# Pacing the zero-fill of the expert input, and unrolling the last output combine so it fetches with slot numbers straight from SBUF

A Trainium2 kernel in raw Bass, reviewed for correctness before it was run.

## The reference

~~~python
import numpy as np
import jax
import jax.numpy as jnp
def _softmax(x, axis=-1):
    return jax.nn.softmax(x, axis=axis)
def _gelu(x):
    return jax.nn.gelu(x, approximate=True)
def _silu(x):
    return jax.nn.silu(x)
def _sigmoid(x):
    return jax.nn.sigmoid(x)
def _layernorm(x, axis=-1, eps=1e-05):
    m = jnp.mean(x, axis=axis, keepdims=True)
    v = jnp.var(x, axis=axis, keepdims=True)
    return (x - m) / jnp.sqrt(v + eps)
def _scatter_add(tgt, idx, src, axis=0):
    return tgt.at[idx].add(src)
def _segment_sum(src, seg, n):
    return jax.ops.segment_sum(src, seg, n)
kernel_name = 'mk_gnn_ffn_d1_gnn_r8_43dfc2'
def setup_inputs(seed: int=0):
    np.random.seed(seed)
    _w = jnp.asarray
    def _rec_inputs():
        import jax
        import jax.numpy as jnp
        _gk = jax.random.key(seed)
        x = -0.0002117 + 1 * jax.random.normal(jax.random.fold_in(_gk, 1), (12500, 256), jnp.float32)
        _s = jax.random.randint(jax.random.fold_in(_gk, 2), (100000,), 0, 12500, jnp.int32)
        _d = jax.random.randint(jax.random.fold_in(_gk, 3), (100000,), 0, 12500, jnp.int32)
        _loop = jnp.arange(12500, dtype=jnp.int32)
        src = jnp.concatenate([_s, _d, _loop])
        dst = jnp.concatenate([_d, _s, _loop])
        _o = jnp.argsort(dst, stable=True)
        src = src[_o]
        dst = dst[_o]
        edge_weight = jax.random.uniform(jax.random.fold_in(_gk, 12), (212500,), jnp.float32, 0.0, 1)
        return (x, src, dst, edge_weight)
    x, src, dst, edge_weight = _rec_inputs()
    def _L0_gnn_setup():
        import jax, jax.numpy as jnp
        import numpy as np
        N_NODES = 12500
        N_EDGES = 400000
        IN_F = 256
        OUT_F = 256
        key = jax.random.key(seed)
        k1, k2, k3, k4, k5, k6 = jax.random.split(key, 6)
        H = jax.random.normal(k1, (N_NODES, IN_F), dtype=jnp.float32)
        row = jax.random.randint(k2, (N_EDGES,), 0, N_NODES)
        col = jax.random.randint(k3, (N_EDGES,), 0, N_NODES)
        edge_index = jnp.stack([row, col], axis=0)
        edge_vals = jax.random.uniform(k4, (N_EDGES,), dtype=jnp.float32)
        stdv = 1.0 / np.sqrt(OUT_F)
        W = jax.random.uniform(k5, (IN_F, OUT_F), dtype=jnp.float32, minval=-stdv, maxval=stdv)
        b = jax.random.uniform(k6, (OUT_F,), dtype=jnp.float32, minval=-stdv, maxval=stdv)
        return {'H': H, 'edge_index': edge_index, 'edge_vals': edge_vals, 'W': W, 'b': b}
    _L0_gnn_all = _L0_gnn_setup()
    _L0_gnn_in = {k: v for k, v in _L0_gnn_all.items() if k in ('W', 'b')}
    del _L0_gnn_all
    def _L0_ffn_setup():
        import jax, jax.numpy as jnp
        import numpy as np
        E = 8
        K = 2
        D = 256
        H = 512
        DOUT = 256
        EPS = 1e-05
        key = jax.random.key(seed)
        ks = jax.random.split(key, 9)
        s = 0.02
        return {'x': jax.random.normal(ks[0], (4, 1024, D), jnp.float32), 'gamma': 1.0 + 0.05 * jax.random.normal(ks[1], (D,), jnp.float32), 'beta': 0.05 * jax.random.normal(ks[2], (D,), jnp.float32), 'Wr': 0.01 * jax.random.normal(ks[3], (D, E), jnp.float32), 'br': jnp.zeros((E,), jnp.float32), 'W1': s * jax.random.normal(ks[4], (E, D, H), jnp.float32), 'b1': s * jax.random.normal(ks[5], (E, H), jnp.float32), 'W2': s * jax.random.normal(ks[6], (E, H, DOUT), jnp.float32), 'b2': s * jax.random.normal(ks[7], (E, DOUT), jnp.float32)}
    _L0_ffn_all = _L0_ffn_setup()
    _L0_ffn_in = {k: v for k, v in _L0_ffn_all.items() if k in ('gamma', 'beta', 'Wr', 'br', 'W1', 'b1', 'W2', 'b2')}
    del _L0_ffn_all
    return {'x': x, 'src': src, 'dst': dst, 'edge_weight': edge_weight, 'L0_gnn_W': _L0_gnn_in['W'], 'L0_gnn_b': _L0_gnn_in['b'], 'L0_ffn_gamma': _L0_ffn_in['gamma'], 'L0_ffn_beta': _L0_ffn_in['beta'], 'L0_ffn_Wr': _L0_ffn_in['Wr'], 'L0_ffn_br': _L0_ffn_in['br'], 'L0_ffn_W1': _L0_ffn_in['W1'], 'L0_ffn_b1': _L0_ffn_in['b1'], 'L0_ffn_W2': _L0_ffn_in['W2'], 'L0_ffn_b2': _L0_ffn_in['b2']}
def reference(x, src, dst, edge_weight, L0_gnn_W, L0_gnn_b, L0_ffn_gamma, L0_ffn_beta, L0_ffn_Wr, L0_ffn_br, L0_ffn_W1, L0_ffn_b1, L0_ffn_W2, L0_ffn_b2):
    import jax
    import jax.numpy as jnp
    def _L0_gnn_ref(H, edge_index, edge_vals, W, b):
        import jax, jax.numpy as jnp
        import numpy as np
        N_NODES = 12500
        N_EDGES = 400000
        IN_F = 256
        OUT_F = 256
        HW = H @ W
        row, col = (edge_index[0], edge_index[1])
        msgs = edge_vals[:, None] * HW[col]
        AHW = jax.ops.segment_sum(msgs, row, num_segments=N_NODES)
        return AHW + b
    def _L0_ffn_ref(x, gamma, beta, Wr, br, W1, b1, W2, b2):
        import jax, jax.numpy as jnp
        import numpy as np
        E = 8
        K = 2
        D = 256
        H = 512
        DOUT = 256
        EPS = 1e-05
        mu = jnp.mean(x, axis=-1, keepdims=True)
        var = jnp.mean(jnp.square(x - mu), axis=-1, keepdims=True)
        xn = (x - mu) * jax.lax.rsqrt(var + EPS) * gamma + beta
        logits = jnp.einsum('bsd,de->bse', xn, Wr) + br
        top_vals, top_idx = jax.lax.top_k(logits, K)
        w = jax.nn.softmax(top_vals, axis=-1)
        w_full = jnp.einsum('bsk,bske->bse', w, jax.nn.one_hot(top_idx, E, dtype=w.dtype))
        y = jnp.zeros(x.shape[:-1] + (DOUT,), x.dtype)
        for e in range(E):
            h = jax.nn.gelu(jnp.einsum('bsd,dh->bsh', xn, W1[e]) + b1[e], approximate=False)
            y_e = jnp.einsum('bsh,hd->bsd', h, W2[e]) + b2[e]
            y = y + y_e * w_full[..., e, None]
        return y
    edge_index = jnp.stack([src, dst])
    x = x + _L0_gnn_ref(_layernorm(x, axis=-1), edge_index, edge_weight, L0_gnn_W, L0_gnn_b)
    x = x + _L0_ffn_ref(_layernorm(x, axis=-1)[None], L0_ffn_gamma, L0_ffn_beta, L0_ffn_Wr, L0_ffn_br, L0_ffn_W1, L0_ffn_b1, L0_ffn_W2, L0_ffn_b2)[0]
    return x
_drawn_inputs = setup_inputs
def setup_inputs(seed=0):
    import zlib
    import numpy as np
    out = dict(_drawn_inputs(seed))
    spreads = {'L0_ffn_br': (0.0, 0.1)}
    factors = {'L0_ffn_gamma': 8.0, 'L0_ffn_beta': 8.0, 'L0_ffn_b1': 8.0, 'L0_ffn_b2': 7.197}
    for name, (base, spread) in spreads.items():
        noise = np.random.default_rng([zlib.crc32(name.encode()), seed]).standard_normal(out[name].shape)
        drawn = base * np.exp(spread * noise) if base else spread * noise
        out[name] = jnp.asarray(drawn.astype(out[name].dtype))
    for name, factor in factors.items():
        out[name] = (out[name] * factor).astype(out[name].dtype)
    return out
~~~

## The kernel before

This version passed the check below.

Parts that the change does not touch are left out, as marked.

~~~python
import itertools
import concourse.bass as bass
from concourse import mybir
from contextlib import ExitStack
f32 = mybir.dt.float32
bf16 = mybir.dt.bfloat16
i32 = mybir.dt.int32
ALU = mybir.AluOpType
ACT = mybir.ActivationFunctionType
AX = mybir.AxisListType
class Steps:
    def __init__(self, engine, semaphore):
        self.engine, self.semaphore = engine, semaphore
        self.before, self.base, self.n = 0, 0, 0
    def __call__(self, instruction, held=None):
        self.n += 1
        instruction.then_inc(self.semaphore, 1)
        self.engine.wait_ge(self.semaphore, self.base + self.n)
        if held is not None:
            self.engine.sem_inc(held, 1)
    def enter(self, i, first, per_round):
        self.before, self.base, self.n, self.per_round = self.before + self.n, 0, 0, per_round
        self.base = (i - first) * per_round + self.before
    def leave(self, rounds):
        assert self.n == self.per_round, (self.n, self.per_round)
        self.before, self.base, self.n = self.before + rounds * self.per_round, 0, 0
# ... lines 27 to 32 left out
def _prod(shape):
# ... lines 34 to 36 left out
    return n
def carve(region, parts):
    at, views = 0, []
    for shape, dt in parts:
# ... lines 41 to 53 left out
def gnn_moe(nc, x, src, dst, edge_weight, gnn_W, gnn_b, gamma, beta, Wr, br, W1, b1_cols, W2, b2, out):
    P = 128
    N, D = x.shape
    E_EDGES = src.shape[0]
    NE, _, H = W1.shape
    KD, KH = D // P, H // P
    EPS = 1e-5
    TILES = ceil_div(N, P)
    PAIRS = TILES // 2
    LAST = N - (TILES - 1) * P
    R0, T0 = 125, 4
    ROUNDS0 = N // (R0 * T0)
    COLS = E_EDGES // P
    TAIL = E_EDGES - COLS * P
    BC = 20
    BLOCKS = ceil_div(COLS + 1, BC)
    EC = (BLOCKS + 1) * BC
    assert BLOCKS % 2 == 0 and 0 < TAIL < P
    NOBUCKET = 127
    W_ = BC + 2
    SL = 64
    CPT = 19
    CAP = CPT * P
    PAGES = CAP // SL
    PACK = 1 << 14
    GT = 256
    PARTS = [(0, 18), (18, 38), (38, PAIRS)]
# ... lines 81 to 83 left out
    LATER = 3
    FFN_STEPS = [(PARTS[0][1] + LATER, PARTS[1][1] + 1, 2), (PARTS[1][1] + LATER, PAIRS, 4)]
    LEFT = 20
    SLOW = 2
    NG = [(b - a) * m for a, b, m in FFN_STEPS] + [ceil_div(groups_of(*PARTS[2]), 2) * 2]
# ... lines 89 to 94 left out
    GROUPS = sum(NG)
    SLOTS = GROUPS * GT
    MAXT = max(2 * (b - a) for a, b in PARTS)
    ctx = ExitStack()
    with ctx:
        def sb(name, shape, dt=f32):
            return ctx.enter_context(nc.sbuf_tensor(name, shape, dt))
        def sem(name):
            return ctx.enter_context(nc.semaphore(name))
        def sem2(name):
            return [sem(f"{name}{s}") for s in range(2)]
        features = nc.dram_tensor("features", [N + 1, D], f32, kind="Internal").ap()
        sums = nc.dram_tensor("sums", [(NOBUCKET + 1) * P, D], f32, kind="Internal").ap()
        pages = nc.dram_tensor("pages", [TILES * PAGES, SL * 2], f32, kind="Internal").ap()
        tokens = nc.dram_tensor("tokens", [TILES * P, D], f32, kind="Internal").ap()
        residual = nc.dram_tensor("residual", [TILES * P, D], f32, kind="Internal").ap()
        expert_in = nc.dram_tensor("expert_in", [SLOTS, D], f32, kind="Internal").ap()
        expert_out = nc.dram_tensor("expert_out", [SLOTS, D], f32, kind="Internal").ap()
# ... lines 113 to 128 left out
        ARENA = 42800
        U = sb("U", [P, ARENA])
        ps = ctx.enter_context(nc.psum_tensor("ps", [P, 8, 512], f32))
# ... lines 132 to 164 left out
        KM = 2 * MAXT
# ... lines 166 to 173 left out
        AGG, TOKT, LOGIT, XT, HB, YB = 0, 2, 3, 4, 5, 7
# ... lines 175 to 191 left out
        s_gathered, s_x_ld, s_res_st, s_tok_st = map(sem2, "s_gathered s_x_ld s_res_st s_tok_st".split())
        s_rhist, s_rprefix, s_gap, s_exp, s_routed = map(sem, "s_rhist s_rprefix s_gap s_exp s_routed".split())
        s_exp_zero = sem("s_exp_zero")
        s_tok_ld, s_sent = sem2("s_tok_ld"), sem2("s_sent")
        s_xT_ps, s_xT, s_h_ps, s_h, s_y_ps, s_y = map(sem, "s_xT_ps s_xT s_h_ps s_h s_y_ps s_y".split())
        s_ld1, s_ld2, s_y_st = map(sem2, "s_ld1 s_ld2 s_y_st".split())
        s_fetch_ld, s_fetched, s_out_st = map(sem2, "s_fetch_ld s_fetched s_out_st".split())
        s_out = sem("s_out")
        def hold(engine, semaphore, value):
            engine.wait_ge(semaphore, value)
            engine.sem_inc(s_held, 1)
# ... lines 203 to 207 left out
        tok_tiles = tokens.rearrange("(t p) d -> p t d", p=P)
        res_tiles = residual.rearrange("(t p) d -> p t d", p=P)
        in_rows = expert_in.rearrange("(g p) d -> p g d", p=P)
        out_rows = expert_out.rearrange("(g p) d -> p g d", p=P)
        W1_e = W1.rearrange("e (k p) h -> p (e k) h", p=P)
        W2_e = W2.rearrange("e (k p) d -> p (e k) d", p=P)
        RUNS = [(0, 1, 0, 0, None), (1, PARTS[0][1] + 1, 0, 0, 0), (PARTS[0][1] + 1, FFN_STEPS[0][0], 0, 0, None),
                (FFN_STEPS[0][0], FFN_STEPS[0][0] + 1, 2, 0, None),
                (FFN_STEPS[0][0] + 1, FFN_STEPS[0][1], 2, 2, 1),
                *((p, p + 1, 4, 2 * (FFN_STEPS[0][1] - FFN_STEPS[0][0]) + 4 * (p - FFN_STEPS[0][1]), None)
                  for p in range(FFN_STEPS[0][1], FFN_STEPS[1][0])),
                (FFN_STEPS[1][0], PAIRS - SLOW, 4, G0[1], None),
                *((p, p + 1, 2, G0[2] - LEFT - 2 * (PAIRS - p), None) for p in range(PAIRS - SLOW, PAIRS))]
        MIXED = NG[2] // 2
        LEFT0 = G0[2] - LEFT
        EARLY, COUNT_AT, ROUTED_AT = 3, 6, 7
        DONE = PARTS[1][1] - 2 * MIXED
        assert 2 < DONE <= PARTS[0][1] and DONE % 2 == 0
        def run_steps(engine, body, routed=None, own=None, per_step=None, begin=None):
            for a, b, m, g0, part in RUNS:
# ... lines 228 to 231 left out
                elif b > a:
                    with engine.Fori(a, b) as p:
                        if own is not None:
                            own.enter(p, a, per_step)
                        body(p, [(p - a) * m + g0 + k for k in range(m)])
                    if own is not None:
                        own.leave(b - a)
                if part is not None and routed is not None:
                    routed(part)
        def is_first(p):
            return isinstance(p, int) and p == 0
        def is_last(p):
            return isinstance(p, int) and p == PAIRS - 1
        def overflowed(engine):
            engine.wait_ge(s_flag, 1)
# ... lines 247 to 249 left out
        def _(sp):
            sp.wait_ge(s_zero, 1)
            for raw, arr in ((src_raw, src), (dst_raw, dst), (w_raw, edge_weight)):
                sp.dma_start(raw[:, 0:COLS], arr[0:COLS * P].rearrange("(p c) -> p c", p=P)).then_inc(s_edge_ld, 16)
                sp.dma_start(raw[0:TAIL, COLS:COLS + 1],
                             arr[COLS * P:E_EDGES].rearrange("(p c) -> p c", c=1)).then_inc(s_edge_ld, 16)
            sp.dma_start(Wg[:, :, :], gnn_W.rearrange("(k p) n -> p k n", p=P)).then_inc(s_const_ld, 16)
            sp.dma_start(Wr_sb[:, :, :], Wr.rearrange("(k p) n -> p k n", p=P)).then_inc(s_const_ld, 16)
            for k, row in enumerate((gnn_b, gamma, beta)):
                sp.dma_start(rows[:, k, :], row.partition_broadcast(P)).then_inc(s_const_ld, 16)
            sp.dma_start(br_row[:, :], br.partition_broadcast(P)).then_inc(s_const_ld, 16)
            for q in range(PAGES // 2):
                rows_q = TILES * 2
                sp.dma_start(pages[q * rows_q:q * rows_q + 112, :], zeros[0:112, 0:2 * SL]).then_inc(s_cleared, 16)
                sp.dma_start(pages[q * rows_q + 112:(q + 1) * rows_q, :], zeros[0:rows_q - 112, 0:2 * SL]).then_inc(s_cleared, 16)
            sp.dma_start(features[0:1, :], zeros[0:1, :]).then_inc(s_cleared, 16)
            def load_round0(i, first):
                if not first:
                    sp.wait_ge(s_xn0, i)
                sp.dma_start(xin, x_rounds[:, bass.ds(i * T0, T0), :]).then_inc(s_xin, 16)
            load_round0(0, True)
            with sp.Fori(1, ROUNDS0) as i:
                load_round0(i, False)
            with sp.Fori(0, GROUPS // 2) as i:
                sp.dma_start(in_rows[:, bass.ds(i * 4, 4), :],
                             zeros[:, None, :].broadcast_to([P, 4, D])).then_inc(s_exp_zero, 16)
            for s in range(2):
                sp.wait_ge(s_page_st[s], 16 * (BLOCKS // 2 + (s == 0)))
            sp.wait_ge(s_hw_st, 16 * ROUNDS0)
            TQ = TILES // 2
            for q in range(2):
                sp.dma_start(rec.rearrange("p (t c) f -> p t (c f)", t=TILES)[:, q * TQ:(q + 1) * TQ, :],
                             page_words[:, q * TQ:(q + 1) * TQ, :]).then_inc(s_rec_ld, 16)
            with sp.If(overflowed(sp) > 0):
                for z in range(0, NOBUCKET + 1, 4):
                    sp.dma_start(sums.rearrange("(t p) d -> p t d", p=P)[:, z:z + 4, :],
                                 zeros[:, None, :].broadcast_to([P, 4, D])).then_inc(s_sums_zero, 16)
                sp.wait_ge(s_column_st, 16 * (COLS + 1))
                sp.dma_start(features[1:N + 1, :], sums[0:N, :]).then_inc(s_sums_copied, 16)
            def load_up(g, h):
                new = sp.value_load(group_new[0:1, bass.ds(g, 1)], min_val=0, max_val=1)
                if not (isinstance(g, int) and g < 2):
                    hold(sp, s_h, (g - 1) * KH)
                sp.dma_start(xs[:, 2 * h:2 * h + 2, :], in_rows[:, bass.ds(g * 2, 2), :]).then_inc(s_ld1[h], 16)
                with sp.If(new > 0):
                    e = sp.value_load(group_ids[0:1, bass.ds(g, 1)], min_val=0, max_val=NE - 1)
# ... lines 296 to 299 left out
            def load_down(g, h):
                new = sp.value_load(group_new[0:1, bass.ds(g, 1)], min_val=0, max_val=1)
                if not (isinstance(g, int) and g < 2):
                    hold(sp, s_y, g - 1)
                with sp.If(new > 0):
                    e = sp.value_load(group_ids[0:1, bass.ds(g, 1)], min_val=0, max_val=NE - 1)
# ... lines 306 to 309 left out
            def store_pair(p, first):
                sp.wait_ge(s_tok, p + 1)
                sp.dma_start(res_tiles[:, bass.ds(p * 2, 2), :], xpair[:, 0:2, :]).then_inc(s_res_st[0], 16)
                sp.dma_start(tok_tiles[:, bass.ds(p * 2, 2), :], tok[:, 0:2, :]).then_inc(s_tok_st[0], 16)
            def sp_step(p, groups):
# ... lines 315 to 340 left out
            def load_dispatch(j, h, first):
                if not first:
                    sp.wait_ge(s_sent[h], (j - h) * 32)
                sp.dma_start(tok_ring[:, 2 * h:2 * h + 2, :], tok_tiles[:, bass.ds(j * 2, 2), :]).then_inc(s_tok_ld[h], 16)
                sp.dma_start(slot_st[h][:, :, :], slot[:, bass.ds(j * 2, 2), :]).then_inc(s_tok_ld[h], 16)
            def dispatch(part):
                a, b = PARTS[part]
                sp.wait_ge(s_routed, part + 1)
                sp.wait_ge(s_tok_st[0], b * 16)
                load_dispatch(a, 0, part == 0)
                load_dispatch(a + 1, 1, part == 0)
                if part == 0:
                    with sp.Fori(a // 2 + 1, b // 2) as i:
                        load_dispatch(i * 2, 0, False)
                        load_dispatch(i * 2 + 1, 1, False)
            def sp_step_sending(p, groups):
                a, b = PARTS[1]
                pairs = list(range(a + 2, b))
                for k, g in enumerate(groups):
# ... lines 360 to 366 left out
            def sp_any_step(p, groups):
                if isinstance(p, int) and p == FFN_STEPS[1][0] - 1:
                    sp_step_sending(p, groups)
                else:
                    sp_step_all(p, groups)
            def tokens_sent(p):
                for part in range(2):
                    if p == FFN_STEPS[part][0]:
                        for s in range(2):
                            sp.wait_ge(s_sent[s], 64 * PARTS[part][1] // 2)
            run_steps(sp, sp_any_step, dispatch, begin=tokens_sent)
            def load_final(j, h, first):
                if not first:
                    hold(sp, s_out, j - 1)
                    sp.wait_ge(s_out_st[h], (j - h) * 8)
                sp.dma_start(out_ring[:, 2 * h:2 * h + 2, :], res_tiles[:, bass.ds(j * 2, 2), :]).then_inc(s_fetch_ld[h], 16)
                sp.dma_start(slot_ft[h][:, :, :], slot[:, bass.ds(j * 2, 2), :]).then_inc(s_fetch_ld[h], 16)
            def store_final(j, h):
                sp.wait_ge(s_out, j + 1)
                sp.dma_start(out_tiles[:, bass.ds(j * 2, 2), :], out_ring[:, 2 * h:2 * h + 2, :]).then_inc(s_out_st[h], 16)
            def load_left(n):
                load_up(LEFT0 + n, n % 2)
                load_down(LEFT0 + n, n % 2)
            load_left(0)
            load_left(1)
            store_pair(PAIRS - 1, False)
            a, b = PARTS[2]
            pairs = iter(range(a, b))
            load_final(0, 0, True)
            load_final(1, 1, True)
            for n in range(2, LEFT):
                load_left(n)
                if n - 2 < DONE:
                    store_final(n - 2, n % 2)
                if n < DONE:
                    load_final(n, n % 2, False)
                if n >= ROUTED_AT:
                    if n == ROUTED_AT:
                        sp.wait_ge(s_routed, 3)
                        sp.wait_ge(s_tok_st[0], b * 16)
                    for j in itertools.islice(pairs, 1):
                        load_dispatch(j, (j - a) % 2, False)
            assert next(pairs, None) is None
            for s in range(2):
                sp.wait_ge(s_sent[s], 64 * (ceil_div(PAIRS, 2) if s == 0 else PAIRS // 2))
            g2 = G0[2]
            def load_group(g, h):
                load_up(g, h)
                load_down(g, h)
            def sp_round(i, last):
                for h in range(2):
                    store_final(i * 2 + (DONE + h - 2), h)
                    if not last:
                        load_up(i * 2 + (g2 + 2 + h), h)
                    load_final(i * 2 + (DONE + h), h, False)
                    if not last:
                        load_down(i * 2 + (g2 + 2 + h), h)
            load_group(g2, 0)
            load_group(g2 + 1, 1)
            load_final(DONE, 0, False)
            load_final(DONE + 1, 1, False)
            load_group(g2 + 2, 0)
            load_group(g2 + 3, 1)
            with sp.Fori(1, MIXED - 1) as i:
                sp_round(i, False)
            sp_round(MIXED - 1, True)
            with sp.Fori(PARTS[1][1] // 2, PAIRS // 2) as i:
                for h in range(2):
                    store_final(i * 2 + (h - 2), h)
                    load_final(i * 2 + h, h, False)
            store_final(PAIRS - 3, 0)
            load_final(PAIRS - 1, 0, False)
            store_final(PAIRS - 2, 1)
            sp.wait_ge(s_out, PAIRS)
            sp.dma_start(out[(TILES - 2) * P:(TILES - 1) * P, :], out_ring[:, 0, :]).then_inc(s_out_st[0], 16)
            sp.dma_start(out[(TILES - 1) * P:N, :], out_ring[0:LAST, 1, :]).then_inc(s_out_st[0], 16)
            sp.wait_ge(s_out_st[0], 16 * (PAIRS // 2 + 2))
            sp.wait_ge(s_out_st[1], 16 * (PAIRS // 2))
        @block.gpsimd
        def _(pool):
            q = nc.gpsimd
            own = Steps(pool, s_pool)
            q.memset(ident[:, :], 0.0)
            q.memset(ones[:, :], 1.0)
            q.iota(page_last[:, :], pattern=[[0, 1]], base=PAGES - 1, channel_multiplier=PAGES, allow_small_or_imprecise_dtypes=True)
            own(q.iota(iota_row[:, :], pattern=[[1, P]], base=0, channel_multiplier=0, allow_small_or_imprecise_dtypes=True))
            q.affine_select(out=ident[:, :], in_=ident[:, :], compare_op=ALU.not_equal, fill=1.0,
                            base=0, pattern=[[-1, P]], channel_multiplier=1)
            q.affine_select(out=real_row[:, :], in_=ones[:, 0:1], compare_op=ALU.is_gt, fill=0.0,
                            base=LAST, pattern=[[0, 1]], channel_multiplier=-1)
            q.memset(kept[:, :], 0.0)
            q.memset(st[:, 0:4], 0.0)
            q.memset(st[:, 5:8], 0.0)
# ... lines 460 to 465 left out
            def weights(k, s, first):
                hold(pool, s_slot_of, k + 1)
                if not first:
                    hold(pool, s_main, k - 1)
                q.tensor_tensor(M[s][:, :, 1:2 * SL:2], at_slot[s].rearrange("p a c -> p c a"), edge_f[s][:, :, 1:2].broadcast_to([P, BC, SL]),
                                ALU.mult).then_inc(s_m2, 1)
            T = TILES
            def list_pages(k, s, first):
                hold(pool, s_lists, k + 1)
                if not first:
                    hold(pool, s_page_st[s], (k - s) * 8)
                ls = lists[s][0:T, :]
                pairs = ls[:, 0:2 * SL].rearrange("p (a f) -> p a f", f=2)
# ... lines 479 to 488 left out
                own(q.tensor_tensor(page[s][0:T, :], kept[0:T, :], part_page[0:T, :], ALU.add), s_held)
                if not (first and s == 0):
                    hold(pool, s_page_st[1 - s], (k + s) * 8 if s == 0 else (k + 1) * 8)
                q.indirect_dma_start(out=pages[:, :], out_offset=bass.IndirectOffsetOnAxis(ap=page_row[s][0:T, 0:1], axis=0),
                                     in_=page[s][0:T, :], in_offset=None, compute_op=ALU.bypass).then_inc(s_page_st[s], 16)
                q.tensor_tensor(number, number, full, ALU.add)
                own(q.tensor_scalar(kept[0:T, :], page[s][0:T, :], still, None, ALU.mult), s_held)
# ... lines 496 to 499 left out
            SP_ = 6
# ... lines 501 to 505 left out
            list_pages(1, 1, True)
            with pool.Fori(1, BLOCKS // 2 - 1) as i:
                own.enter(i, 1, 2 * SP_)
                weights(i * 2 + 1, 1, False)
                list_pages(i * 2, 0, False)
                weights(i * 2 + 2, 0, False)
                list_pages(i * 2 + 1, 1, False)
            own.leave(BLOCKS // 2 - 2)
            weights(BLOCKS - 1, 1, False)
            list_pages(BLOCKS - 2, 0, False)
            list_pages(BLOCKS - 1, 1, False)
            pool.wait_ge(s_page_st[0], 16 * (BLOCKS // 2))
            pool.wait_ge(s_page_st[1], 16 * (BLOCKS // 2))
            own(q.tensor_scalar(page_row[0][0:T, :], st[0:T, 4:5], page_last[0:T, :], None, ALU.min))
            q.indirect_dma_start(out=pages[:, :], out_offset=bass.IndirectOffsetOnAxis(ap=page_row[0][0:T, 0:1], axis=0),
                                 in_=kept[0:T, :], in_offset=None, compute_op=ALU.bypass).then_inc(s_page_st[0], 16)
            over = st[0:T, 6:8]
            q.tensor_scalar(over[:, 0:1], st[0:T, 5:6], float(SL), None, ALU.is_gt)
            q.tensor_scalar(over[:, 1:2], st[0:T, 4:5], page_last[0:T, :], None, ALU.is_gt).then_inc(s_over, 1)
            pool.wait_ge(s_hw_st, 16 * ROUNDS0)
            def column(c, first):
                hold(pool, s_column, c + 1)
                q.indirect_dma_start(out=c_feat[:, :], out_offset=None, in_=features[:, :],
                                     in_offset=bass.IndirectOffsetOnAxis(ap=c_dst[:, 0:1], axis=0),
                                     compute_op=ALU.bypass).then_inc(s_feat_ld, 16)
                q.indirect_dma_start(out=c_sum[:, :], out_offset=None, in_=sums[:, :],
                                     in_offset=bass.IndirectOffsetOnAxis(ap=c_src[:, 0:1], axis=0),
                                     compute_op=ALU.bypass).then_inc(s_sum_ld, 16)
                hold(pool, s_column_sum, c + 1)
                q.indirect_dma_start(out=sums[:, :], out_offset=bass.IndirectOffsetOnAxis(ap=c_src[:, 0:1], axis=0),
                                     in_=c_sum[:, :], in_offset=None, compute_op=ALU.bypass).then_inc(s_column_st, 16)
            with pool.If(overflowed(pool) > 0):
                q.iota(c_word[:, :], pattern=[[P, TILES]], base=1, channel_multiplier=PACK + 1).then_inc(s_sum_words, 1)
                pool.wait_ge(s_sums_zero, 16 * (NOBUCKET + 1) // 4)
                column(0, True)
                with pool.Fori(1, COLS + 1) as c:
                    column(c, False)
                pool.wait_ge(s_sums_copied, 16)
            def gather_tile(p, s):
                if not is_first(p):
                    hold(pool, s_agg, p * 2 + (s - 1))
                hold(pool, s_staged, p * 2 + (s + 1))
                for c in range(CPT):
                    q.indirect_dma_start(
                        out=gathered[:, s * CPT + c, :], out_offset=None, in_=features[:, :],
                        in_offset=bass.IndirectOffsetOnAxis(ap=idx[s][:, c:c + 1], axis=0),
                        compute_op=ALU.bypass).then_inc(s_gathered[s], 16)
            def gather_pair(p):
                gather_tile(p, 0)
                gather_tile(p, 1)
            def send(j, h, last):
                hold(pool, s_tok_ld[h], (j + (2 - h)) * 16)
                for t in range(2):
                    parts = LAST if last and t == 1 else P
                    for k in range(2):
                        q.indirect_dma_start(
                            out=expert_in[:, :],
                            out_offset=bass.IndirectOffsetOnAxis(ap=slot_st[h][0:parts, t, k:k + 1], axis=0),
                            in_=tok_ring[0:parts, 2 * h + t, :], in_offset=None,
                            compute_op=ALU.bypass).then_inc(s_sent[h], 16)
            def send_part(part):
                a, b = PARTS[part]
                with pool.Fori(0, (b - a) // 2) as i:
                    send(i * 2 + a, 0, False)
                    send(i * 2 + (a + 1), 1, False)
                if (b - a) % 2:
                    send(b - 1, 0, b == PAIRS)
            def gather_run(a, b):
                if a == 0:
                    gather_pair(0)
                    a = 1
                with pool.Fori(a, b) as p:
                    gather_pair(p)
            gather_run(0, PARTS[0][1] + 2)
            pool.wait_ge(s_exp_zero, 16 * (GROUPS // 2))
            send_part(0)
            gather_run(PARTS[0][1] + 2, FFN_STEPS[1][0])
            send_part(1)
            gather_run(FFN_STEPS[1][0], PAIRS)
            def fetch(j, h, first, last, answers):
                if not first:
                    hold(pool, s_out, j - 1)
                hold(pool, s_fetch_ld[h], (j + (2 - h)) * 16)
                for t in range(2):
                    parts = LAST if last and t == 1 else P
                    for k in range(2):
                        q.indirect_dma_start(
                            out=y_ring[0:parts, 4 * h + 2 * t + k, :], out_offset=None, in_=answers,
                            in_offset=bass.IndirectOffsetOnAxis(ap=slot_ft[h][0:parts, t, k:k + 1], axis=0),
                            compute_op=ALU.bypass).then_inc(s_fetched[h], 16)
            for s in range(2):
                pool.wait_ge(s_y_st[s], 16 * (G0[1] // 2))
            for j in range(DONE):
                fetch(j, j % 2, j < 2, False, expert_out[0:G0[1] * GT, :])
            send_part(2)
            for s in range(2):
                pool.wait_ge(s_y_st[s], 16 * (G0[2] // 2))
            earlier = expert_out[0:G0[2] * GT, :]
            with pool.Fori(DONE // 2, PARTS[1][1] // 2) as i:
                fetch(i * 2, 0, False, False, earlier)
                fetch(i * 2 + 1, 1, False, False, earlier)
            for s in range(2):
                pool.wait_ge(s_y_st[s], 16 * (GROUPS // 2))
            with pool.Fori(PARTS[1][1] // 2, PAIRS // 2) as i:
                fetch(i * 2, 0, False, False, expert_out[:, :])
                fetch(i * 2 + 1, 1, False, False, expert_out[:, :])
            fetch(PAIRS - 1, 0, False, True, expert_out[:, :])
        @block.vector
        def _(dve):
            v = nc.vector
            step = Steps(dve, s_dve)
            v.memset(src_raw[:, COLS:COLS + 1], NOBUCKET * P)
            v.memset(dst_raw[:, COLS:COLS + 1], 0)
            v.memset(zeros[:, :], 0.0)
            v.memset(eps[:, :], EPS)
            v.memset(w_raw[:, COLS:COLS + 1], 0.0).then_inc(s_zero, 1)
            v.memset(small0[:, :], 0.0)
            v.memset(small[:, :], 0.0)
            v.memset(seen[:, :], 0)
            for s in range(2):
                v.memset(oh[s][:, :, 0:2], 0.0)
            v.memset(hi[:, COLS:EC], float(NOBUCKET))
            v.memset(fields[:, COLS:EC, :], 0.0)
            step(v.memset(reset[:, :], 1.0))
            step(v.memset(reset.rearrange("p (b c) -> p b c", c=W_)[:, :, 0:2], 0.0))
            dve.wait_ge(s_edge_ld, 16 * 6)
            src_hi = ohf_a.rearrange("p a b -> p (a b)").bitcast(i32)[:, 0:COLS + 1]
            src_lo = ohf_b.rearrange("p a b -> p (a b)").bitcast(i32)[:, 0:COLS + 1]
# ... lines 634 to 695 left out
            SA, SN = 11, 2
# ... lines 697 to 811 left out
            SD = 8
            def dve_step(p, groups):
# ... lines 814 to 817 left out
                if not is_first(p):
                    norms(p - 1, isinstance(p, int) and p == 1)
                experts(groups[:m], 0)
                if not is_last(p):
# ... lines 822 to 825 left out
            def route(part, beside=lambda: None):
                a, b = PARTS[part]
                t0, nt = 2 * a, 2 * (b - a)
                kt = 2 * nt
                dve.wait_ge(s_logit, b)
                L = logits[:, t0:t0 + nt, :]
# ... lines 832 to 849 left out
                beside()
                if b == PAIRS:
                    for k in range(2):
                        z = oh12[:, (k + 1) * nt - 1, :]
# ... lines 854 to 876 left out
                step(v.tensor_tensor(rd3[:, :, 0], ps[:, LOGIT, P:P + NE], first_, ALU.add))
                step(v.tensor_tensor_scan(rc_, rr, rd, 0.0, ALU.mult, ALU.add))
                step(v.tensor_tensor(rc3[:, :, 1:ww], rc3[:, :, 1:ww], rd3[:, :, 1:ww], ALU.mult))
                beside()
                rank_f = eq.rearrange("p a b -> p (a b)")[:, 0:kt]
                step(v.tensor_reduce(rank_f, rc3[:, :, 1:ww].rearrange("p e t -> p t e"), AX.X, ALU.add))
                step(v.tensor_copy(slot[:, t0:t0 + nt, :].rearrange("p t k -> p k t"), rank_f.rearrange("p (k t) -> p k t", k=2)))
                ng = NG[part]
                ge = rcum.rearrange("p e t -> p (e t)")[0:1, 0:NE * ng].rearrange("p (e g) -> p e g", e=NE)
                gf = score.rearrange("p a b -> p (a b)")[0:1, 0:ng]
                step(v.tensor_tensor(ge, iota_row[0:1, None, 0:ng].broadcast_to([1, NE, ng]),
                                     end_[0:1, :, None].broadcast_to([1, NE, ng]), ALU.is_ge))
                step(v.tensor_reduce(gf, ge.rearrange("p e g -> p g e"), AX.X, ALU.add))
                step(v.tensor_scalar(gf, gf, float(NE - 1), None, ALU.min))
                v.tensor_copy(group_ids[0:1, G0[part]:G0[part] + ng], gf)
                step(v.memset(group_new[0:1, G0[part]:G0[part] + 2], 1))
                step(v.tensor_tensor(group_new[0:1, G0[part] + 2:G0[part] + ng], gf[:, 2:ng], gf[:, 0:ng - 2], ALU.not_equal))
                dve.sem_inc(s_routed, 1)
            onehots(0, 0, True)
            run_steps(dve, dve_step, route, step, SD)
            def final(j, h, last):
                hold(dve, s_fetched[h], (j + (2 - h)) * 32)
                for k in range(2):
                    for t in range(2):
                        n = LAST if last and t == 1 else P
                        o = out_ring[0:n, 2 * h + t, :]
                        ins = v.scalar_tensor_tensor(o, y_ring[0:n, 4 * h + 2 * t + k, :],
                                                     gate[0:n, k, bass.ds(j * 2 + t, 1)], o, ALU.mult, ALU.add)
                    if k == 0:
                        step(ins)
                ins.then_inc(s_out, 1)
            left = iter(range(LEFT))
            def beside():
                n = next(left)
                move_xT(LEFT0 + n)
                add_b2(LEFT0 + n - 1, (n + 1) % 2)
                if 1 <= n <= DONE:
                    final(n - 1, (n - 1) % 2, False)
            residual_sum(PAIRS - 1)
            beside()
            norms(PAIRS - 1, False)
            for _ in range(1, EARLY):
                beside()
            scores(PAIRS - 1)
            route(2, beside)
            for _ in range(LEFT - ROUTED_AT):
                beside()
            add_b2(G0[2] - 1, 1)
            g2 = G0[2]
            move_xT(g2)
            move_xT(g2 + 1)
            add_b2(g2, 0)
            with dve.Fori(1, MIXED) as i:
                step.enter(i, 1, 2)
                move_xT(i * 2 + g2)
                add_b2(i * 2 + (g2 - 1), 1)
                final(i * 2 + (DONE - 2), 0, False)
                move_xT(i * 2 + (g2 + 1))
                add_b2(i * 2 + g2, 0)
                final(i * 2 + (DONE - 1), 1, False)
            step.leave(MIXED - 1)
            add_b2(GROUPS - 1, 1)
            with dve.Fori(PARTS[1][1] // 2 - 1, PAIRS // 2) as i:
                step.enter(i, PARTS[1][1] // 2 - 1, 2)
                final(i * 2, 0, False)
                final(i * 2 + 1, 1, False)
            step.leave(PAIRS // 2 - PARTS[1][1] // 2 + 1)
            final(PAIRS - 1, 0, True)
        @block.scalar
        def _(act):
            a = nc.scalar
            act.wait_ge(s_zero, 1)
            def convert(k, s, first):
                act.wait_ge(s_oh, k + 1)
                if not first:
                    act.wait_ge(s_main, k - 1)
                a.activation(ohf[s], oh[s][:, :, 2:W_], ACT.Copy).then_inc(s_ohf, 1)
            def lists_out(k, s, first):
                act.wait_ge(s_main, k + 1)
                if not first:
                    act.wait_ge(s_listed, k - 1)
                a.activation(lists[s][0:TILES, :], ps[0:TILES, 6 + s, 0:2 * SL + 1], ACT.Copy).then_inc(s_lists, 1)
            def std0(i):
                act.wait_ge(s_var0, i + 1)
                a.activation(small0[0:R0, 32:36], small0[0:R0, 25:32:2], ACT.Sqrt, bias=eps[0:R0, :]).then_inc(s_std0, 1)
            def xT0_out(i):
                act.wait_ge(s_xT0_ps, i + 1)
                a.activation(xT0.rearrange("p a b -> p (a b)").rearrange("p (q c) -> p q c", q=2),
# ... lines 965 to 986 left out
            act_round(1, False, True)
            with act.Fori(2, ROUNDS0) as i:
                act_round(i, False, False)
            xT0_out(ROUNDS0 - 1)
            features_out(ROUNDS0 - 1, False)
            with act.Fori(ROUNDS0, BLOCKS // 2 - 1) as i:
                convert(i * 2 + 1, 1, False)
                lists_out(i * 2, 0, False)
                convert(i * 2 + 2, 0, False)
                lists_out(i * 2 + 1, 1, False)
            convert(BLOCKS - 1, 1, False)
            lists_out(BLOCKS - 2, 0, False)
            lists_out(BLOCKS - 1, 1, False)
            def stage(t, s, first):
                if not first:
# ... lines 1002 to 1015 left out
            def gelu(g, h):
                for k in range(KH):
                    if k % 2 == 0:
                        act.wait_ge(s_h_ps, g * KH + (k + 2))
                    if k == 0 and not (isinstance(g, int) and g == 0):
                        act.wait_ge(s_y_ps, g)
                    a.activation(hT[:, k, :], ps[:, HB + k // 2, GT * (k % 2):GT * (k % 2) + GT],
# ... lines 1023 to 1075 left out
        def _(pe):
# ... lines 1077 to 1137 left out
            pe.wait_ge(s_hw, ROUNDS0)
            pe.wait_ge(s_lists, BLOCKS)
            pe.wait_ge(s_over, 1)
            mm(ps[0:1, 5, 0:2], ones[0:TILES, 0:1], st[0:TILES, 6:8], start=True, stop=True).then_inc(s_over_ps, 1)
# ... lines 1142 to 1257 left out
def kernel(**inputs):
# ... lines 1259 to 1272 left out
    for name, value in given.items():
        a = _np.ascontiguousarray(value)
        arrays[f"in_{name}"] = a
        args.append(nc.dram_tensor(f"in_{name}", a.shape, _mybir.dt.from_np(a.dtype), kind="ExternalInput").ap())
    out = nc.dram_tensor("out", arrays["in_x"].shape, f32, kind="ExternalOutput").ap()
# ... lines 1278 to 1281 left out
~~~

## The change

The zeroing of `expert_in` is spread over the last page-list blocks, so that its large DMAs do not compete with the first phase's loads and stores. In the output tail, pairs 38 to 48 are unrolled on SP, Pool and DVE. Pool can then take its gather offsets directly from `slot` instead of waiting for a copy in `slot_ft`. The residual load therefore no longer gates the gathers, and DVE waits on that load itself before it combines.

~~~diff
--- before.py
+++ after.py
@@ -270,8 +270,9 @@
             load_round0(0, True)
             with sp.Fori(1, ROUNDS0) as i:
                 load_round0(i, False)
             with sp.Fori(0, GROUPS // 2) as i:
+                sp.wait_ge(s_page_st[0], i * 4 + (16 * BLOCKS // 2 - 4 * (GROUPS // 2)))
                 sp.dma_start(in_rows[:, bass.ds(i * 4, 4), :],
                              zeros[:, None, :].broadcast_to([P, 4, D])).then_inc(s_exp_zero, 16)
             for s in range(2):
                 sp.wait_ge(s_page_st[s], 16 * (BLOCKS // 2 + (s == 0)))
@@ -429,14 +430,13 @@
             load_group(g2 + 3, 1)
             with sp.Fori(1, MIXED - 1) as i:
                 sp_round(i, False)
             sp_round(MIXED - 1, True)
-            with sp.Fori(PARTS[1][1] // 2, PAIRS // 2) as i:
-                for h in range(2):
-                    store_final(i * 2 + (h - 2), h)
-                    load_final(i * 2 + h, h, False)
-            store_final(PAIRS - 3, 0)
-            load_final(PAIRS - 1, 0, False)
+            for j in range(PARTS[1][1], PAIRS):
+                h = j % 2
+                store_final(j - 2, h)
+                sp.wait_ge(s_out_st[h], (j - h) * 8)
+                sp.dma_start(out_ring[:, 2 * h:2 * h + 2, :], res_tiles[:, j * 2:j * 2 + 2, :]).then_inc(s_fetch_ld[h], 16)
             store_final(PAIRS - 2, 1)
             sp.wait_ge(s_out, PAIRS)
             sp.dma_start(out[(TILES - 2) * P:(TILES - 1) * P, :], out_ring[:, 0, :]).then_inc(s_out_st[0], 16)
             sp.dma_start(out[(TILES - 1) * P:N, :], out_ring[0:LAST, 1, :]).then_inc(s_out_st[0], 16)
@@ -581,19 +581,21 @@
             send_part(0)
             gather_run(PARTS[0][1] + 2, FFN_STEPS[1][0])
             send_part(1)
             gather_run(FFN_STEPS[1][0], PAIRS)
-            def fetch(j, h, first, last, answers):
-                if not first:
-                    hold(pool, s_out, j - 1)
-                hold(pool, s_fetch_ld[h], (j + (2 - h)) * 16)
+            def take(h, slots, last, answers):
                 for t in range(2):
                     parts = LAST if last and t == 1 else P
                     for k in range(2):
                         q.indirect_dma_start(
                             out=y_ring[0:parts, 4 * h + 2 * t + k, :], out_offset=None, in_=answers,
-                            in_offset=bass.IndirectOffsetOnAxis(ap=slot_ft[h][0:parts, t, k:k + 1], axis=0),
+                            in_offset=bass.IndirectOffsetOnAxis(ap=slots[0:parts, t, k:k + 1], axis=0),
                             compute_op=ALU.bypass).then_inc(s_fetched[h], 16)
+            def fetch(j, h, first, last, answers):
+                if not first:
+                    hold(pool, s_out, j - 1)
+                hold(pool, s_fetch_ld[h], (j + (2 - h)) * 16)
+                take(h, slot_ft[h], last, answers)
             for s in range(2):
                 pool.wait_ge(s_y_st[s], 16 * (G0[1] // 2))
             for j in range(DONE):
                 fetch(j, j % 2, j < 2, False, expert_out[0:G0[1] * GT, :])
@@ -605,12 +607,12 @@
                 fetch(i * 2, 0, False, False, earlier)
                 fetch(i * 2 + 1, 1, False, False, earlier)
             for s in range(2):
                 pool.wait_ge(s_y_st[s], 16 * (GROUPS // 2))
-            with pool.Fori(PARTS[1][1] // 2, PAIRS // 2) as i:
-                fetch(i * 2, 0, False, False, expert_out[:, :])
-                fetch(i * 2 + 1, 1, False, False, expert_out[:, :])
-            fetch(PAIRS - 1, 0, False, True, expert_out[:, :])
+            pool.wait_ge(s_routed, 3)
+            for j in range(PARTS[1][1], PAIRS):
+                pool.wait_ge(s_out, j - 1)
+                take(j % 2, slot[:, j * 2:j * 2 + 2, :], j == PAIRS - 1, expert_out[:, :])
         @block.vector
         def _(dve):
             v = nc.vector
             step = Steps(dve, s_dve)
@@ -894,8 +896,10 @@
                 dve.sem_inc(s_routed, 1)
             onehots(0, 0, True)
             run_steps(dve, dve_step, route, step, SD)
             def final(j, h, last):
+                if isinstance(j, int) and j >= PARTS[1][1]:
+                    dve.wait_ge(s_fetch_ld[h], 32 * (PARTS[1][1] // 2) + 16 * ((j - PARTS[1][1]) // 2 + 1))
                 hold(dve, s_fetched[h], (j + (2 - h)) * 32)
                 for k in range(2):
                     for t in range(2):
                         n = LAST if last and t == 1 else P
@@ -935,13 +939,10 @@
                 add_b2(i * 2 + g2, 0)
                 final(i * 2 + (DONE - 1), 1, False)
             step.leave(MIXED - 1)
             add_b2(GROUPS - 1, 1)
-            with dve.Fori(PARTS[1][1] // 2 - 1, PAIRS // 2) as i:
-                step.enter(i, PARTS[1][1] // 2 - 1, 2)
-                final(i * 2, 0, False)
-                final(i * 2 + 1, 1, False)
-            step.leave(PAIRS // 2 - PARTS[1][1] // 2 + 1)
+            for j in range(PARTS[1][1] - 2, PAIRS - 1):
+                final(j, j % 2, False)
             final(PAIRS - 1, 0, True)
         @block.scalar
         def _(act):
             a = nc.scalar
~~~

## The check

The check is the build for the chip, then a run in the instruction-level simulator with its race detector on. The run must end, and the outputs must be finite and agree with the reference within bounds. The ways it can end:

A. it passes
B. a data race: two accesses to the same memory (SBUF, PSUM or DRAM) that nothing orders, a PSUM bank conflict among them
C. a semaphore race: a wait that different increments can meet, or an increment or clear that is not ordered with a wait and can change what the wait sees
D. deadlock or hang: instructions wait on each other for ever, whether the build finds the cycle, the simulator stops, or the run times out
E. NaN or inf turns up in an output or on the way
F. wrong values: finite, but they differ from the reference by more than the check allows
G. a read of memory that was never written or still holds another tile's data, or an access out of bounds
H. the build refuses the kernel: no space, an operand or instruction that the hardware rules do not allow, or a check of the builder such as low-precision accumulation
I. the chip stops the program with an error

## The review, before the run

Constants: TILES = 98, PAIRS = 49, LAST = 84, BLOCKS = 84. The RUNS table gives G0[1] = 44 and G0[2] = 92. NG[2] is probably 30, so GROUPS = 122, MIXED = 15 and DONE = 8.

**Paced zero-fill.**
- The wait is `i * 4 + (16 * BLOCKS // 2 - 4 * (GROUPS // 2))`, which runs from 428 to 668 over 61 trips. The top value is 668 whatever GROUPS is.
- The 42 even blocks raise `s_page_st[0]` to 672, so every wait can be met.
- Pool waits on `s_exp_zero` only before `send_part(0)`, after all page stores. SP's next statement already waited for 688, so no cycle appears.
- Page stores of one parity are serialised by `hold(pool, s_page_st[s], (k - s) * 8)`. No two increments of this semaphore are therefore in flight together.
- Most thresholds are not multiples of 16 (428 = 26·16 + 12). On the chip such a value falls inside one DMA's sixteen increments, and the Trainium skill's DMA page says it does not tell which bytes have landed. Nothing here depends on those bytes, because the wait only paces writes to `expert_in`. The remaining risk is a checker that objects to a partial threshold.
- `zeros` is read later in time, but the added wait removes no ordering. Completion is still collected by `s_exp_zero`.

**SP tail.**
- `sp_round(MIXED - 1, True)` ends with load 37, and the new loop covers 38 to 48.
- Each trip waits `s_out >= j - 1` inside `store_final(j - 2, h)`. It then waits `s_out_st[h] >= (j - h) * 8`, which covers every earlier store of that parity, and reloads that half of `out_ring`.
- The dropped `hold(sp, s_out, j - 1)` duplicated the wait in `store_final`.
- Stores 46 and 47 and the split last pair match the old order. The end counts are unchanged: 26 even stores and 24 odd ones.

**`s_fetch_ld`.**
- Pairs 0 to 37 give 19 loads per parity at 32 each, which is 608. Later pairs add 16 each.
- DVE waits `32 * 19 + 16 * ((j - 38) // 2 + 1)`: 624 for j = 38 and 39, 640 for j = 40 and 41. These match.
- Load 38 starts after `final(36)`, which follows Pool's wait for 608. Load 40 starts after `final(38)`, which itself waited for 624. Increments of one parity stay ordered.
- The old transitive ordering of `out_ring` through Pool is replaced by DVE's direct wait.

**Pool tail.**
- `slot` is written by a stepped `tensor_copy` before `dve.sem_inc(s_routed, 1)`. Pool waits `s_routed >= 3`.
- The old code read `slot` through SP until the end, so its storage stays live.
- `slot[:, j * 2:j * 2 + 2, :]` followed by `[0:parts, t, k:k + 1]` is one offset per partition. It names the same elements that were copied to `slot_ft`. The last tile reads only 84 partitions.
- `y_ring` half j % 2 is free once `final(j - 2)` is done, and `pool.wait_ge(s_out, j - 1)` says that. The wait on `s_y_st` for all groups stays in front.
- `take` still gives 64 increments per pair, so `(j + (2 - h)) * 32` holds up to 1600 at j = 48.

**DVE tail.**
- The mixed loop ends at `final(35)`. The new range is 36 to 47, then 48, so no pair is missed or repeated.
- `isinstance(j, int)` keeps loop registers out of the comparison. No register-indexed call reaches 38.
- Each `final` makes one `step`. Straight-line steps after `leave` were already used by `route(2)` and `final(PAIRS - 1, ...)`, so this adds no new form of counting.

**Liveness.** DVE 38 needs SP load 38 and Pool take 38. Beyond the waits on `s_y_st` and `s_routed` in front of Pool's loop, both need only `s_out >= 37`, and SP's load also needs its own earlier store. The chain advances one pair at a time.

**Numerics.** The arithmetic and the order of summation are unchanged.

**Least trusted place:** the partial DMA thresholds in the zero-fill loop. After that comes the hand-over of `out_ring` ordering to `s_fetch_ld`, whose counts do close.

A 86%, B 3%, C 4%, D 2%, E 0.5%, F 1.5%, G 1%, H 1.5%, I 0.5%.

Forecast: A.

## The result

The version failed with a semaphore race.

~~~text
SemaphoreRace: SP (I-11862) waits for semaphore $117 s_page_st0 >= 428, which can be met part-way through Pool (I-4417) (incremented it to 368), Pool (I-4417) (incremented it to 384), Pool (I-4417) (incremented it to 400), Pool (I-4417) (incremented it to 416), Pool (I-4417) (incremented it to 432): on hardware the wait may pass before all of it has landed.
~~~

## The repair

A later version passed the same check. Against the failing version:

~~~diff
--- before.py
+++ after.py
@@ -264,22 +264,27 @@
                 sp.dma_start(pages[q * rows_q + 112:(q + 1) * rows_q, :], zeros[0:rows_q - 112, 0:2 * SL]).then_inc(s_cleared, 16)
             sp.dma_start(features[0:1, :], zeros[0:1, :]).then_inc(s_cleared, 16)
             def load_round0(i, first):
                 if not first:
                     sp.wait_ge(s_xn0, i)
                 sp.dma_start(xin, x_rounds[:, bass.ds(i * T0, T0), :]).then_inc(s_xin, 16)
             load_round0(0, True)
             with sp.Fori(1, ROUNDS0) as i:
                 load_round0(i, False)
-            with sp.Fori(0, GROUPS // 2) as i:
-                sp.wait_ge(s_page_st[0], i * 4 + (16 * BLOCKS // 2 - 4 * (GROUPS // 2)))
+            def zero_slots(i):
                 sp.dma_start(in_rows[:, bass.ds(i * 4, 4), :],
                              zeros[:, None, :].broadcast_to([P, 4, D])).then_inc(s_exp_zero, 16)
+            assert GROUPS % 4 == 2 and 2 * ROUNDS0 + GROUPS // 4 <= BLOCKS
+            zero_slots(0)
+            with sp.Fori(0, GROUPS // 4) as i:
+                sp.wait_ge(s_listed, i + 2 * ROUNDS0)
+                zero_slots(i * 2 + 1)
+                zero_slots(i * 2 + 2)
             for s in range(2):
                 sp.wait_ge(s_page_st[s], 16 * (BLOCKS // 2 + (s == 0)))
             sp.wait_ge(s_hw_st, 16 * ROUNDS0)
             TQ = TILES // 2
             for q in range(2):
                 sp.dma_start(rec.rearrange("p (t c) f -> p t (c f)", t=TILES)[:, q * TQ:(q + 1) * TQ, :],
                              page_words[:, q * TQ:(q + 1) * TQ, :]).then_inc(s_rec_ld, 16)
             with sp.If(overflowed(sp) > 0):
                 for z in range(0, NOBUCKET + 1, 4):
~~~

## Why

**The fault.** The change added one wait to the zero-fill loop on SP:

`sp.wait_ge(s_page_st[0], i * 4 + (16 * BLOCKS // 2 - 4 * (GROUPS // 2)))`

The semaphore is raised only by DMAs. Each even-parity page store on Pool ends in `.then_inc(s_page_st[s], 16)`, so its value after whole stores is a multiple of 16. The wait instead moves in steps of 4.

**The arithmetic.**
- E_EDGES = 212500 gives COLS = 1660, so BLOCKS = ceil(1661 / 20) = 84 and `16 * BLOCKS // 2` is 672.
- The message names 428, which is 672 - 4 * 61. So GROUPS // 2 is 61, and 428 is the threshold of trip i = 0.
- 428 = 26 * 16 + 12. It lies above 416, the value after 26 stores, and below 432, the value after 27.
- The thresholds are 428, 432, 436 and so on up to 668. Only i = 1, 5, ..., 57 give multiples of 16. That is 15 of 61 trips, so 46 trips ask for a value inside one store.

A DMA posts its sixteen as separate increments from its engines. The 27th store can therefore meet `>= 428` with twelve of them in and four outstanding. The tool says this: "which can be met part-way through Pool (I-4417)", with 432 as the last value listed.

**The repair.** The loop's wait on `s_page_st[0]` is gone, replaced by:

`sp.wait_ge(s_listed, i + 2 * ROUNDS0)`

`act.wait_ge(s_listed, k - 1)` already reads this semaphore as one count per block; the increments themselves are among the lines left out. On that reading every integer is a state that a complete step reaches, and no threshold falls inside an increment. With ROUNDS0 = 25 the waits run from 50 to 79. The second half of the assert, `2 * ROUNDS0 + GROUPS // 4 <= BLOCKS`, is 50 + 30 <= 84, so every value is reached.

The rest of the hunk keeps the fill whole at the new pace. `zero_slots(0)` runs unpaced, then thirty trips issue two fills each: 1 + 60 = 61. That matches Pool's unchanged `pool.wait_ge(s_exp_zero, 16 * (GROUPS // 2))`. `GROUPS % 4 == 2` makes that split exact. The pace is also about the same: four fills per even store before, two per block now.

This is a cure of the partial wait, not a way round the message, because no wait on a fraction of a DMA remains here. The wait guarded no data in either form. The version before the change had none at this place and passed.

The unrolled tail on SP, Pool and DVE, the `take` split and the new `s_fetch_ld` wait have nothing to do with the failure. The repair leaves them as they are and the version passes.

**Not settled.** The tool lists five increments, from 368 to 432, although `hold(pool, s_page_st[s], (k - s) * 8)` lets Pool start a store only after the earlier ones of that parity have landed. Why it lists the earlier four is not shown. Rounding the old thresholds to multiples of 16 might also have passed (not run).

## On a chip

Probably no wrong values here: the Trainium skill's DMA page says that an intermediate count does not tell which bytes have landed, so the wait can really pass early. By the code, though, it only times writes of zeros to `expert_in`, which read nothing of the page stores and are collected by `s_exp_zero`. A chip run is not shown.

## The review in hindsight

The review named the cause and chose another letter. It worked out "428 = 26·16 + 12", said that such a value falls inside one DMA's sixteen increments, and ranked the place as the least trusted.

The step that went wrong is resting on "Nothing here depends on those bytes, because the wait only paces writes to `expert_in`". That is true by the code, but it argues only about harm to data. The check's semaphore rule concerns the wait itself: whether increments can meet it part-way. The review did name the risk of "a checker that objects to a partial threshold", but gave no grounds for thinking it small, and left C at 4%.

"No two increments of this semaphore are therefore in flight together" did not help either. One store alone posts sixteen increments, so serialising the stores cannot make 428 a whole state.

The code pointed the other way. The other DMA waits printed come to multiples of 16: `(k - s) * 8` with k - s even, `(j - h) * 8` with j - h even, `(j - h) * 32`, `(j + (2 - h)) * 16`. Among the lines printed, this one alone stepped by 4 on a semaphore raised by 16. The counts for the tail were right and the later pass bears them out.

## What to carry to other kernels

When a wait is added on a semaphore that only DMAs of 16 raise, work out its threshold for every trip and require a multiple of 16; a stride of 4 failed here even though the wait only sets a pace. On a semaphore raised only by DMAs of 16, a wait that a DMA in flight can meet needs a multiple of 16, but that is not enough: two DMAs in flight on one semaphore can together reach it before the earlier one has landed. To pace work more finely than whole DMAs, look for a semaphore that complete steps raise by one, as the repair does. Judge a wait by what can meet it as well as by the data behind it, since the race detector refused this one although it protected nothing.
